# A change to a kernel

A Trainium2 kernel in raw Bass. Each change is traced through the code before it is run; then its result is given, and at the end why.

## The inputs

From the reference program:

~~~python
kernel_name = 'mk_early_fusion_d4_tok_img768_r4_f5456f'
~~~

The reference program's inputs, by name, type and shape:

~~~text
x: float32 [16, 1, 256, 256]
txt: float32 [16, 128, 192]
L0_tok_w: float32 [192, 1024]
L0_tok_b: float32 [192]
L0_attn_Wq: float32 [192, 192]
L0_attn_Wk: float32 [192, 192]
L0_attn_Wv: float32 [192, 192]
L0_ffn_router_w: float32 [8, 192]
L0_ffn_Wg: float32 [8, 768, 192]
L0_ffn_Wu: float32 [8, 768, 192]
L0_ffn_Wd: float32 [8, 192, 768]
L1_attn_Wqkv: float32 [576, 192]
L1_attn_Wproj: float32 [192, 192]
L1_attn_bproj: float32 [192]
L1_attn_s_q: float32 []
L1_attn_s_k: float32 []
L1_attn_s_v: float32 []
L1_attn_s_attn: float32 []
L1_attn_s_after: float32 []
L1_ffn_Wr: float32 [16, 192]
L1_ffn_W1: float32 [16, 192, 768]
L1_ffn_b1: float32 [16, 768]
L1_ffn_W2: float32 [16, 768, 192]
L1_ffn_b2: float32 [16, 192]
L2_attn_W_qkv: float32 [192, 576]
L2_attn_W_proj: float32 [192, 192]
L2_attn_b_proj: float32 [192]
L2_attn_gamma: float32 [192]
L2_attn_beta: float32 [192]
L2_attn_random_features: float32 [64, 16]
L2_ffn_weights_in: float32 [21, 192]
L2_ffn_weights_out: float32 [21, 192]
L3_attn_w_qkv: float32 [576, 192]
L3_attn_w_proj: float32 [192, 192]
L3_attn_b_proj: float32 [192]
L3_ffn_phi: float32 [64, 16, 192]
L3_ffn_ln_g: float32 [64, 192]
L3_ffn_ln_b: float32 [64, 192]
L3_ffn_w1: float32 [64, 192, 384]
L3_ffn_b1: float32 [64, 384]
L3_ffn_w2: float32 [64, 384, 192]
L3_ffn_b2: float32 [64, 192]
~~~

## The kernel

This version passes the check below. Parts that the changes do not touch are left out, as marked.

~~~python
from contextlib import ExitStack
import numpy as np
import concourse.bass as bass
from concourse import mybir
F32 = mybir.dt.float32
BF16 = mybir.dt.bfloat16
I32 = mybir.dt.int32
U32 = mybir.dt.uint32
ALU = mybir.AluOpType
ACT = mybir.ActivationFunctionType
AXX = mybir.AxisListType.X
B, N, D = 16, 192, 192
H2 = 96
TILES = 2 * B
T = B * N
LANES = 2
TURNS = B // LANES
HEADS, DH = 12, 16
GROUPS = 3
ROUND = 12582912.0
EPS = 1e-5
def ds(start, size):
    return bass.ds(start, size)
class Core:
    def __init__(self, nc, ctx):
        self.nc, self.ctx, self.sems = nc, ctx, []
        self.h = self.sb("h", [H2, TILES, D])
        self.cent = self.sb("cent", [H2, TILES, D])
# ... lines 29 to 31 left out
    def sb(self, name, shape, dt=F32, ctx=None):
        return (ctx or self.ctx).enter_context(self.nc.sbuf_tensor(name, shape, dt))
    def ps(self, name, shape, ctx, dt=F32):
        return ctx.enter_context(self.nc.psum_tensor(name, shape, dt))
# ... lines 36 to 46 left out
def embed(k, patchesT, tok_wT, tok_b, txt, visits):
    nc, h = k.nc, k.h
    PF, PT = 1024, 64
    FC = PF // 128
# ... lines 51 to 53 left out
        bias = k.sb("tok_bias", [1, D], ctx=ctx)
        zeros = k.sb("tok_zeros", [128, 8 * D], ctx=ctx)
# ... lines 56 to 60 left out
        src = patchesT.rearrange("(c p) t -> p c t", p=128)
# ... lines 62 to 111 left out
def norm_stats(k, name, src=None):
# ... lines 113 to 116 left out
        both, apart, squares, spread, within, var, std, warm = (
            k.sb(f"{name}_{x}", [H2, TILES], ctx=ctx) for x in ("both", "apart", "squares", "spread", "within", "var", "std", "warm"))
# ... lines 119 to 146 left out
def normed_rows(k, out, b):
    for t in range(2):
        at = ds(b * 2 + t, 1)
        last = k.nc.vector.tensor_scalar(out[:, t:t + 1, :], k.h[:, at, :], k.mean[:, at], k.rstd[:, at],
                                         ALU.subtract, ALU.mult)
    return last
def turn(pe, k, out, rows):
    for dh in range(2):
        for th in range(2):
            last = pe.transpose(out[:, dh * N + th * H2:dh * N + th * H2 + H2],
                                rows[:, th, dh * H2:dh * H2 + H2], k.ident[0:H2, 0:H2])
    return last
def split2(x):
    return x.rearrange("p (a n) -> p a n", a=2)
# ... lines 161 to 163 left out
        wq, wk, wv = (k.sb(f"a0_w{x}", [H2, 2, D], ctx=ctx) for x in "qkv")
        def lanes(name, shape, dt=F32):
            return [k.sb(f"a0_{name}{u}", shape, dt, ctx=ctx) for u in range(LANES)]
        rows, xT, qT, kT, v = (lanes(x, [H2, 2, D]) for x in ("rows", "xT", "qT", "kT", "v"))
        prob, probT = (lanes(x, [H2, 2, N]) for x in ("prob", "probT"))
        nmax, psum_, den, rden = (lanes(x, [H2, 2]) for x in ("nmax", "psum", "den", "rden"))
        bank = [[k.ps(f"a0_bank{u}{j}", [128, 512], ctx) for j in range(4)] for u in range(LANES)]
        S = {x: k.sem(f"a0_{x}") for x in (
            "w_in", "rows", "turned", "xT", "qkv", "qT", "kT", "v", "scores", "nmax", "prob", "probs_turned",
            "probT", "out", "den", "rden", "added")}
# ... lines 174 to 241 left out
                    nc.vector.tensor_copy(kT[u][:], view(u, 2)).then_inc(S["kT"], 1)
# ... lines 243 to 248 left out
                    nc.vector.tensor_scalar(den[u][:], psum_[u][:], float(D) ** 0.5, None, ALU.mult).then_inc(S["den"], 1)
# ... lines 250 to 260 left out
FC = FF // 128
# ... lines 262 to 270 left out
        rows = [k.sb(f"{name}_rows{u}", [H2, 2, D], ctx=ctx) for u in range(SCORE_LANES)]
        xT = [k.sb(f"{name}_xT{u}", [H2, 2, D], ctx=ctx) for u in range(SCORE_LANES)]
        pT = [k.ps(f"{name}_pT{u}", [128, 512], ctx) for u in range(SCORE_LANES)]
        pL = [p[0:H2, 2 * D:2 * D + 2 * E] for p in pT]
        w_in, rowed, turned, copied, kept, scored, logged, added = (
            k.sem(f"{name}_{x}") for x in ("w_in", "rowed", "turned", "copied", "kept", "scored", "logged", "row_added"))
# ... lines 277 to 341 left out
        gap, e, den, rden = (small(x) for x in ("gap", "e", "den", "rden"))
# ... lines 343 to 348 left out
        before = k.ps(f"{name}_before", [128, 512], ctx)
        total = k.ps(f"{name}_total", [128, 512], ctx)
        step, counted, to_exp, exped, masked, summed = (
            k.sem(f"{name}_{x}") for x in ("step", "counted", "to_exp", "exped", "masked", "summed"))
# ... lines 353 to 453 left out
def add_expert_biases(k, name, gate, b2, E, on_gpsimd=None):
    nc, h = k.nc, k.h
    with ExitStack() as ctx:
        w = k.sb(f"{name}_b2", [E, D], ctx=ctx)
        rows = [k.sb(f"{name}_g{u}", [H2, 2, E], ctx=ctx) for u in range(ML)]
# ... lines 459 to 461 left out
        w_in, rowed, turned, copied, summed = (k.sem(f"{name}_g{x}") for x in ("w_in", "rowed", "turned", "copied", "summed"))
# ... lines 463 to 515 left out
def experts(k, name, visits, answers, expert_of, E, w_in1, w_in2, w_down, b1):
# ... lines 517 to 520 left out
    with ExitStack() as ctx:
# ... lines 522 to 525 left out
        bias = None if gated else two("b1_", [128, FC])
        rows, xT = two("vrows", [128, RC, D]), two("vxT", [H2, 2, ROWS])
# ... lines 528 to 532 left out
        loaded = [k.sem(f"{name}_loaded{r}") for r in range(2)]
# ... lines 534 to 536 left out
        turned, copied, lifted, gates, hidden, lowered, outed = (
            k.sem(f"{name}_v{x}") for x in ("turned", "copied", "lifted", "gates", "hidden", "lowered", "outed"))
# ... lines 539 to 575 left out
            def step(i, ahead):
                for r in range(2):
                    n = i * 2 + r
                    pe.wait_ge(loaded[r], (i + 1) * 32)
                    pe.wait_ge(copied, n + 1)
                    for j in range(FC):
                        pe.wait_ge(hidden, (n + 2) * FC + j + 1)
                        for a, w in enumerate((w1, w2) if gated else (w1,)):
                            for d in range(2):
                                last = pe.matmul(pg[j % 3][:, a * ROWS:(a + 1) * ROWS], w[r][:, d, j * 128:(j + 1) * 128],
                                                 xT[r][:, d, :], start=(d == 0), stop=(d == 1))
                        last.then_inc(lifted, 1)
                if ahead:
                    for r in range(2):
                        turn_rows(i + 1, r)
                for r in range(2):
                    n = i * 2 + r
                    pe.wait_ge(down_loaded[r], i * 16 + 16)
                    pe.wait_ge(hidden, (n + 3) * FC + 3)
                    pe.wait_ge(outed, n + 1)
                    for c in range(RC):
                        for j in range(FC):
                            last = pe.matmul(po[r][:, c * D:c * D + D], hid[r][:, j, c * 128:c * 128 + 128],
                                             wd[r][:, j, :], start=(j == 0), stop=(j == FC - 1))
                    last.then_inc(lowered, 1)
# ... lines 601 to 604 left out
        def _(act):
# ... lines 606 to 609 left out
            def step(i, ahead):
                for r in range(2):
                    n = i * 2 + r
                    for j in range(FC):
                        act.wait_ge(lifted, (n + 2) * FC + j + 1)
                        if gated:
                            act.wait_ge(hidden, (n + 2) * FC + j + 2)
                            nc.scalar.activation(silu[j % 2][:], pg[j % 3][:, 0:ROWS], ACT.Silu).then_inc(gates, 1)
                        else:
                            nc.scalar.activation(hid[r][:, j, :], pg[j % 3][:, 0:ROWS], ACT.Gelu,
                                                 bias=bias[r][:, j:j + 1]).then_inc(hidden, 1)
                if ahead:
                    keep_turned(i + 1)
                for r in range(2):
                    act.wait_ge(outed, 2 + i * 2 + r + 1)
                    act.dma_start(answers[ds((i * 2 + r) * ROWS, ROWS), :].rearrange("(c p) d -> p c d", p=128),
                                  out[r][:]).then_inc(stored[r], 16)
# ... lines 627 to 648 left out
def collect(k, name, answers, wts, place_of, parts=4):
    nc, h = k.nc, k.h
    with ExitStack() as ctx:
        got = [k.sb(f"{name}_got{r}", [H2, TILES, D], ctx=ctx) for r in range(2)]
        come = [k.sem(f"{name}_come{p}") for p in range(parts)]
        scaled, added = k.sem(f"{name}_scaled"), k.sem(f"{name}_added")
# ... lines 655 to 691 left out
PAD = GROUPS * 128
VA = DH + 1
def thirds(bank):
    return bank[:].rearrange("p b (a n) -> p (b a) n", n=256)[:, 0:GROUPS, 0:N]
def times_turned(pe, out, turned_rows, w):
    for t in range(2):
        for d in range(2):
            last = pe.matmul(out[:, t, :], turned_rows[:, d, t * H2:t * H2 + H2], w[:, d, :],
                             start=(d == 0), stop=(d == 1))
    return last
def attention1(k, wqk_src, wv_src, wproj_src, bias_src, steps_src):
# ... lines 703 to 705 left out
    with ExitStack() as ctx:
        def one(name, shape, dt=F32):
            return k.sb(f"a1_{name}", shape, dt, ctx=ctx)
        def ring(n, name, shape, dt=F32):
            return [one(f"{name}{r}", shape, dt) for r in range(n)]
        wqk, wv, wp, bias = one("wqk", [H2, 2, 2 * PAD]), one("wv", [H2, 2, D]), one("wp", [128, GROUPS, D]), one("bias", [H2, D])
        s = one("s", [128, 5])
        inv, fac = one("inv", [128, 5]), one("fac", [128, 4])
        rows, xT = one("rows", [H2, 2, D]), one("xT", [H2, 2, D])
# ... lines 715 to 717 left out
        at_s, at_c, at = ring(A_RING, "at_s", [H2, 2 * N]), ring(L_RING, "at_c", [H2, 2 * N]), ring(L_RING, "at", [H2, 2 * N], BF16)
# ... lines 719 to 723 left out
        S = {x: k.sem(f"a1_{x}") for x in (
            "loaded", "cleared", "consts", "biased", "rows", "turned", "xT", "v_in", "v_scaled", "v_clipped", "v",
            "qk_in", "qk_scaled", "qk_clipped", "qk", "scores", "at_scaled", "at_clipped", "at", "weighed",
            "o_scaled", "o_clipped", "o", "projected", "added")}
        block = ctx.enter_context(nc.Block())
        both = split2(turns[0:H2, 0:2 * D])
        def all_steps(engine, step):
            step(0, 0, True, False, True)
            with engine.Fori(0, (B - 4) // 2) as i:
                step(i * 2 + 1, 1, True, True, True)
                step(i * 2 + 2, 0, True, True, True)
            step(B - 3, 1, True, True, True)
            step(B - 2, 0, True, True, True)
            step(B - 1, 1, True, True, False)
            step(B, 0, False, True, False)
# ... lines 739 to 757 left out
        def _(pe):
# ... lines 759 to 772 left out
            def step(n, u, front, back, ahead):
                if front:
                    pe.wait_ge(S["qk"], n + 1)
                for hd in range(HEADS):
# ... lines 777 to 782 left out
                    if ahead and hd == 0:
                        pe.wait_ge(S["rows"], n + 2)
                        if back:
                            pe.wait_ge(S["added"], n)
                        pe.wait_ge(S["v_scaled"], n + 1)
                        turn(pe, k, turns[0:H2], rows).then_inc(S["turned"], 1)
                    if ahead and 2 <= hd < 2 + 2 * GROUPS:
# ... lines 790 to 792 left out
                        if hd == 1 + 2 * GROUPS:
                            last.then_inc(S["qk_in"], 1)
                            times_turned(pe, both, xT, wv).then_inc(S["v_in"], 1)
                    if front and hd in (7, 11):
                        pe.wait_ge(S["at"], n * HEADS + hd - 3)
                        if back and hd == 7:
                            pe.wait_ge(S["o_scaled"], n)
# ... lines 800 to 806 stand in the diff
                        for t in range(2):
                            for g in range(GROUPS):
                                last = pe.matmul(both[:, t, :], o[:, g, t * H2:t * H2 + H2], wp[:, g, :],
                                                 start=(g == 0), stop=(g == GROUPS - 1))
                        last.then_inc(S["projected"], 1)
                if front:
                    pe.wait_ge(S["at"], n * HEADS + HEADS)
                    weigh(u, GROUPS - 1)
            pe.wait_ge(S["loaded"], 80)
            pe.wait_ge(S["rows"], 1)
            turn(pe, k, turns[0:H2], rows).then_inc(S["turned"], 1)
# ... lines 818 to 822 left out
            times_turned(pe, both, xT, wv).then_inc(S["v_in"], 1)
            all_steps(pe, step)
        @block.scalar
        def _(act):
            def keep_x(n):
                act.wait_ge(S["turned"], n + 1)
                nc.scalar.activation(xT[:], both, ACT.Copy).then_inc(S["xT"], 1)
# ... lines 830 to 837 left out
            def step(n, u, front, back, ahead):
                for hd in range(HEADS):
                    if front:
                        act.wait_ge(S["scores"], n * HEADS + hd + 1)
                        act.wait_ge(S["at_clipped"], n * HEADS + hd + 1)
                        nc.scalar.activation(at_s[hd % A_RING][:], s_bank[0:H2, hd % S_RING, 0:2 * N], ACT.Relu,
                                             scale=fac[0:H2, 1:2]).then_inc(S["at_scaled"], 1)
                    if ahead and hd == 0:
                        keep_x(n + 1)
                    if back and hd == 2:
                        act.wait_ge(S["weighed"], 2 + n * GROUPS)
                        nc.scalar.activation(o_s[:], thirds(o_bank), ACT.Identity, scale=fac[:, 3:4]).then_inc(S["o_scaled"], 1)
                    if ahead and hd == 8:
                        scale_qk(n + 1)
                        scale_v(n + 1)
# ... lines 853 to 858 left out
        def _(dve):
# ... lines 860 to 863 left out
            def clip_qk(n):
                dve.wait_ge(S["qk_scaled"], n + 1)
                clipped(qk_c[:], qk_s[:]).then_inc(S["qk_clipped"], 1)
# ... lines 867 to 869 left out
            def round_v(n, u):
                dve.wait_ge(S["v_clipped"], n + 1)
                rounded(v[u][:, :, :, 0:DH], v_c[:].rearrange("p t (h e) -> p t h e", h=HEADS)).then_inc(S["v"], 1)
            def round_qk(n, u):
# ... lines 874 to 878 left out
                last.then_inc(S["qk"], 1)
            def unshift(n, u, hd):
                dve.wait_ge(S["at_clipped"], A_RING + n * HEADS + hd + 1)
                r = (HEADS * u + hd) % L_RING
                nc.vector.tensor_scalar(at[r][:], at_c[r][:], ROUND, None, ALU.subtract).then_inc(S["at"], 1)
# ... lines 884 to 889 stand in the diff
                        dve.wait_ge(S["at_scaled"], S_RING + n * HEADS + hd + 1)
                        nc.vector.tensor_scalar(at_c[(HEADS * u + hd) % L_RING][:], at_s[hd % A_RING][:], TOP, ROUND,
# ... lines 892 to 894 left out
                    if back and hd == 4:
                        dve.wait_ge(S["o_scaled"], n)
                        clipped(o_c[:], o_s[:]).then_inc(S["o_clipped"], 1)
                    if ahead and hd == 6 and (not isinstance(n, int) or n < B - 2):
                        dve.wait_ge(S["turned"], n + 2)
                        normed_rows(k, rows, n + 2).then_inc(S["rows"], 1)
                    if back and hd == 5:
# ... lines 902 to 909 stand in the diff
                if ahead:
                    clip_v(n + 1)
                if back:
                    dve.wait_ge(S["projected"], n)
                    dve.wait_ge(S["biased"], n)
                    hb = h[:, ds(n * 2 - 2, 2), :]
                    nc.vector.scalar_tensor_tensor(out=hb, in0=both, scalar=s[0:H2, 4:5], in1=hb,
                                                   op0=ALU.mult, op1=ALU.add).then_inc(S["added"], 1)
                if ahead:
                    round_v(n + 1, w)
            dve.wait_ge(S["loaded"], 80)
            for c, (of, ahead) in enumerate((("weighed", 2), ("at_scaled", S_RING), ("at_clipped", A_RING), ("added", 1))):
                nc.vector.memset(o_c[:, 0, c:c + 1], 0.0).then_inc(S[of], ahead)
            nc.vector.reciprocal(inv[:], s[:]).then_inc(S["consts"], 1)
            dve.wait_ge(S["consts"], 1)
            nc.vector.tensor_scalar(fac[:, 0:1], s[:, 0:1], s[:, 1:2], DH ** -0.5 / N, ALU.mult, ALU.mult)
# ... lines 926 to 929 left out
            normed_rows(k, rows, 0).then_inc(S["rows"], 1)
# ... lines 931 to 936 left out
def attention3(k, wqk_src, wv_src, wproj_src):
# ... lines 938 to 940 left out
    with ExitStack() as ctx:
        wqk = k.sb("a3_wqk", [H2, 2, 2 * PAD], ctx=ctx)
        wv = k.sb("a3_wv", [H2, 2, D], ctx=ctx)
        wp = k.sb("a3_wp", [128, GROUPS, D], ctx=ctx)
        def two(name, shape):
            return [k.sb(f"a3_{name}{u}", shape, ctx=ctx) for u in range(2)]
        rows, xT = two("rows", [H2, 2, D]), two("xT", [H2, 2, D])
# ... lines 948 to 954 left out
        raw, rden, oT = (k.sb(f"a3_{x}", [128, GROUPS, N], ctx=ctx) for x in ("raw", "rden", "oT"))
# ... lines 956 to 959 left out
        S = {x: k.sem(f"a3_{x}") for x in (
            "loaded", "cleared", "preset", "rows", "turned", "xT", "q_in", "k_in", "v_in", "q", "k", "v", "scores", "low",
            "low_turned", "q_low", "scoresT", "prob", "out", "raw", "spread", "rden", "oT", "projected", "added")}
        block = ctx.enter_context(nc.Block())
        both = split2(turns[0:H2, 0:2 * D])
        def all_steps(engine, step):
            step(0, 0, True, False, False, True)
            step(1, 1, True, True, False, True)
            with engine.Fori(0, (B - 4) // 2) as i:
                step(i * 2 + 2, 0, True, True, True, True)
                step(i * 2 + 3, 1, True, True, True, True)
            step(B - 2, 0, True, True, True, True)
            step(B - 1, 1, True, True, True, False)
            step(B, 0, False, True, True, False)
            step(B + 1, 1, False, False, True, False)
# ... lines 975 to 1081 left out
        def _(act):
# ... lines 1083 to 1085 left out
            def keep_kv(n, u):
                act.wait_ge(S["k_in"], n + 1)
                for j in range(4):
                    at = slice(32 * j, 32 * j + 32)
                    nc.scalar.activation(k_head[u][at, 3 * j:3 * j + 3, :], thirds(t_bank)[at], ACT.Identity,
                                         bias=seventeenth[at, :]).then_inc(S["k"], 1)
# ... lines 1092 to 1095 left out
            def step(n, u, front, back, late, ahead):
                w = 1 - u
                for hd in range(HEADS):
                    if back:
                        act.wait_ge(S["scoresT"], (n - 1) * HEADS + hd + 1)
                        nc.scalar.activation(probT[hd % P_RING][:], t_bank[0:H2, hd % T_RING, 0:2 * N], ACT.Exp,
                                             scale=SCALE).then_inc(S["prob"], 1)
                    if ahead and hd == 6:
                        keep_x(n + 1, w)
                if back:
                    act.wait_ge(S["out"], n)
                    nc.scalar.activation(raw[:], thirds(o_bank), ACT.Copy).then_inc(S["raw"], 1)
                if ahead:
                    keep_kv(n + 1, w)
# ... lines 1110 to 1115 left out
        def _(dve):
# ... lines 1117 to 1119 left out
            def step(n, u, front, back, late, ahead):
                w = 1 - u
                if ahead:
                    normed_rows(k, rows[w], n + 1).then_inc(S["rows"], 1)
                for hd in range(HEADS):
                    if front:
                        dve.wait_ge(S["scores"], n * HEADS + hd + 1)
                        nc.vector.tensor_reduce(low[:, :, hd % 3 * 4 + hd // 3, DH], split2(s_bank[0:H2, hd % S_RING, 0:2 * N]),
                                                AXX, ALU.max, negate=True).then_inc(S["low"], 1)
                    if late and hd == 5:
                        dve.wait_ge(S["projected"], n - 1)
                        hb = h[:, ds(n * 2 - 4, 2), :]
                        nc.vector.tensor_tensor(hb, both, hb, ALU.add).then_inc(S["added"], 1)
                if front:
                    dve.wait_ge(S["low_turned"], n + 1)
                    nc.vector.tensor_tensor(q_low[:], q[:], s_bank[:, :, 0:N], ALU.add).then_inc(S["q_low"], 1)
                if ahead:
                    keep_q(n + 1)
                if back:
                    dve.wait_ge(S["spread"], n)
                    nc.vector.reciprocal(rden[:], thirds(o_bank)).then_inc(S["rden"], 1)
                    dve.wait_ge(S["rden"], n)
                    nc.vector.tensor_tensor(oT[:], raw[:], rden[:], ALU.mult).then_inc(S["oT"], 1)
            nc.vector.tensor_reduce(seventeenth[:], k.ident[:, DH:128:32], AXX, ALU.add).then_inc(S["preset"], 1)
            nc.vector.tensor_copy(pick[:].rearrange("p (j e) -> p j e", e=32),
                                  k.ident[:, DH:128:32].unsqueeze(2).broadcast_to([128, 4, 32])).then_inc(S["preset"], 1)
            dve.wait_ge(S["preset"], 4)
            normed_rows(k, rows[0], 0).then_inc(S["rows"], 1)
            keep_q(0)
            all_steps(dve, step)
# ... lines 1150 to 1302 stand in the diff
        gamma = k.sb("gamma", [H2, D], ctx=ctx)
        beta = k.sb("beta", [H2, D], ctx=ctx)
        scaled = k.sb("an_scaled", [H2, TILES, D], ctx=ctx)
        loaded, scaled_, moved, grown = (k.sem(f"an_{x}") for x in ("loaded", "scaled_up", "moved", "grown"))
# ... lines 1307 to 1309 left out
        def _(sp):
            sp.dma_start(gamma[:], gamma_src.broadcast_to([H2, D])).then_inc(loaded, 16)
            sp.dma_start(beta[:], beta_src.broadcast_to([H2, D])).then_inc(loaded, 16)
        @block.gpsimd
        def _(pool):
            pool.wait_ge(loaded, 32)
# ... lines 1316 to 1339 left out
def walk_tree(k, logits, coeff):
    nc = k.nc
    LAST = NODES - 1
    with ExitStack() as ctx:
# ... lines 1344 to 1347 left out
        step, gelued = k.sem("tree_step"), k.sem("tree_gelued")
# ... lines 1349 to 1353 left out
        def _(dve):
# ... lines 1355 to 1364 left out
            first, level = 0, 0
            while first <= LAST:
# ... lines 1367 to 1383 left out
                first, level = 2 * first + 1, level + 1
# ... lines 1385 to 1403 left out
RING = 4
XA = D + 1
def slots_prepare(k, phiT, xnT, phi, token_low):
    nc = k.nc
    EPS_PHI = 1e-6
    with ExitStack() as ctx:
        sq = k.sb("sp_sq", [H2, 2, SLOTS], ctx=ctx)
        norm, root, scale = (k.sb(f"sp_{x}", [H2, 2, PER], ctx=ctx) for x in ("norm", "root", "scale"))
        rows = [k.sb(f"sp_rows{u}", [H2, 2, D], ctx=ctx) for u in range(LANES)]
        xT = [k.sb(f"sp_xT{u}", [H2, 2, D], ctx=ctx) for u in range(LANES)]
        low = [k.sb(f"sp_low{u}", [H2, 2], ctx=ctx) for u in range(LANES)]
        bank = [k.ps(f"sp_bank{u}", [128, 4, 512], ctx) for u in range(LANES)]
        S = {x: k.sem(f"sp_{x}") for x in ("loaded", "squared", "normed", "step", "rooted", "scaled", "ones", "rows",
                                          "turned", "xT", "kept", "logits", "low", "spread", "spread_kept")}
# ... lines 1418 to 1466 left out
            nc.vector.tensor_reduce(scale[:], sq[:].rearrange("c a (n p) -> c a p n", p=PER), AXX, ALU.add).then_inc(S["step"], 1)
# ... lines 1468 to 1488 left out
def slots_ffn(k, a):
    nc, h, cent = k.nc, k.h, k.cent
    with ExitStack() as ctx:
# ... lines 1492 to 1495 left out
        def lanes(name, shape, n=SL):
            return [k.sb(f"s_{name}{u}", shape, ctx=ctx) for u in range(n)]
# ... lines 1498 to 1508 left out
        xT = lanes("xT", [H2, 2, N])
# ... lines 1510 to 1516 left out
        rows = [y[0:H2, :, 0:D] for y in ys]
        bank = [k.ps(f"s_bank{u}", [128, 2, 512], ctx) for u in range(SL)]
        S = {x: k.sem(f"s_{x}") for x in (
            "small", "ones", "cleared", "quarter", "xT", "rows", "logits", "slot_low", "c_shifted", "dispT", "disp_turned",
            "disp", "slots", "step", "aggr", "var", "rstd", "normed", "normed_turned", "rowsT",
            "affine", "lifted", "hid", "lowered", "outT", "yT", "comb", "y_turned", "ys", "summed",
            "added", "finish")}
        loaded = [k.sem(f"s_loaded{r}") for r in range(RING)]
        block = ctx.enter_context(nc.Block())
        def pair(u, j, rows=128, n=N):
# ... lines 1527 to 1548 left out
                        nc.gpsimd.tensor_copy(xT[u][:], xnT[:, :, ds((i * SL + u) * N, N)]).then_inc(S["xT"], 1)
# ... lines 1550 to 1633 left out
        def _(act):
            act.wait_ge(S["small"], 64)
            act.wait_ge(S["ones"], SL)
            with act.Fori(0, QUARTERS) as q:
                nc.scalar.activation(warm[:], half[:, 0:1], ACT.Exp)
                with act.Fori(0, B // SL) as i:
                    for u in range(SL):
                        n = q * B + i * SL + u
                        act.wait_ge(S["c_shifted"], n + 1)
                        for c in range(QC):
                            last = nc.scalar.activation(dispT[u][:, c, :], pair(u, 0)[:, c, :], ACT.Exp,
                                                        bias=slot_low[u][:, c:c + 1], accum_out=ssum[u][:, c:c + 1])
# ... lines 1646 to 1757 left out
                        nc.vector.tensor_tensor(total[:, at], total[:, at], got[:, :, D], ALU.add).then_inc(S["added"], 1)
# ... lines 1759 to 1772 left out
def build(nc, a, out, stages=99, inject=None):
    with ExitStack() as ctx:
        k = Core(nc, ctx)
        rows = tiles_of(16) * ROWS
        visits = nc.dram_tensor("visits", (rows, D), F32, kind="Internal").ap()
        steps = [
# ... lines 1779 to 1782 left out
            lambda: moe(k, "f0", 8, visits, a["L0_ffn_router_wT"], a["L0_ffn_WgT"], a["L0_ffn_WuT"], a["L0_ffn_WdT"], None, None),
            lambda: norm_stats(k, "n2"),
            lambda: attention1(k, a["L1_attn_WqkT"], a["L1_attn_WvT"], a["L1_attn_WprojT"], a["L1_attn_bproj"], a["L1_attn_steps"]),
# ... lines 1786 to 1792 stand in the diff
            lambda: tree_ffn(k, a["L2_ffn_weights_inT"], a["L2_ffn_weights_out"]),
            lambda: norm_stats(k, "n7"),
            lambda: attention3(k, a["L3_attn_WqkT"], a["L3_attn_WvT"], a["L3_attn_WprojT"]),
# ... lines 1796 to 1800 left out
        for step in steps[:stages]:
# ... lines 1802 to 1810 left out
def layout(x):
# ... lines 1812 to 1828 left out
    def padded(w):
        z = np.zeros((2 * HEADS, 32, D), w.dtype)
        z[:, 0:DH] = w.reshape(2 * HEADS, DH, D)
        return z.reshape(2 * PAD, D).T
    for at, qkv, proj in (("L1_attn", "Wqkv", "Wproj"), ("L3_attn", "w_qkv", "w_proj")):
        w = x[f"{at}_{qkv}"]
        a[f"{at}_WqkT"] = padded(w[0:2 * D].reshape(2, 4, GROUPS, DH, D).transpose(0, 2, 1, 3, 4).reshape(2 * D, D))
        a[f"{at}_WvT"] = w[2 * D:].T
        w = np.zeros((HEADS, 32, D), x[f"{at}_{proj}"].dtype)
        w[:, 0:DH] = x[f"{at}_{proj}"].T.reshape(HEADS, DH, D)
        if at == "L3_attn":
            w[0, DH] = x["L3_attn_b_proj"]
        a[f"{at}_WprojT"] = w.reshape(HEADS * 32, D)
    a["L1_attn_bproj"] = x["L1_attn_bproj"].reshape(1, D)
    a["L2_attn_Wqkv"], a["L2_attn_Wproj"] = x["L2_attn_W_qkv"], x["L2_attn_W_proj"]
# ... lines 1844 to 1854 stand in the diff
    for n in ("w1", "w2"):
        a[n] = x[f"L3_ffn_{n}"]
    for n, c in (("ln_g", H2), ("ln_b", H2), ("b1", 128), ("b2", H2)):
        w = x[f"L3_ffn_{n}"]
        a[n] = w.reshape(EXPERTS3, -1, c).transpose(2, 1, 0)
    a["L1_attn_steps"] = np.stack([x[f"L1_attn_{n}"] for n in ("s_q", "s_k", "s_v", "s_attn", "s_after")]).reshape(1, 5)
    return {n: np.ascontiguousarray(v) for n, v in a.items()}
def kernel(**inputs):
# ... lines 1863 to 1866 left out
    aps = {n: nc.dram_tensor(f"in_{n}", v.shape, mybir.dt.from_np(v.dtype), kind="ExternalInput").ap()
# ... lines 1868 to 1872 left out
~~~

## The check

Each version is built for the chip and then run in the instruction-level simulator with its race detector on. The run must end, and the outputs must be finite and agree with the reference within bounds. A version can fail by a data race, a semaphore race, a deadlock, NaN or inf, wrong values, a read of memory that it has not written, or a refusal by the build. The simulator fills memory that was never written with NaN and refuses most reads of bytes that still belong to an earlier tile.

## Change 1, to the kernel above

~~~diff
--- before.py
+++ after.py
@@ -800,7 +800,7 @@
                         if hd == 7:
                             pe.wait_ge(S["v"], n + 1)
                         weigh(u, (hd - 7) // 4)
-                    if back and hd == 9:
+                    if back and hd == 10:
                         pe.wait_ge(S["o"], n)
                         if ahead:
                             pe.wait_ge(S["v_scaled"], n + 2)
@@ -884,6 +884,8 @@
             def step(n, u, front, back, ahead):
                 w = 1 - u
                 for hd in range(HEADS):
+                    if ahead and hd == 9:
+                        clip_qk(n + 1)
                     if front:
                         if hd % 4 == 0:
                             dve.wait_ge(S["weighed"], n * GROUPS + hd // 4 + 1)
@@ -902,8 +904,6 @@
                         dve.wait_ge(S["o_clipped"], n)
                         rounded(o[:], o_c[:]).then_inc(S["o"], 1)
                     if ahead and hd == 9:
-                        clip_qk(n + 1)
-                    if ahead and hd == 10:
                         round_qk(n + 1, w)
                 if front:
                     unshift(n, u, HEADS - 1)
@@ -1150,153 +1150,179 @@
 FEATURES = 64
 HALF_HEADS = HEADS // 2
 PAIRS = HEADS // 2
-def attention2(k, wqkv_src, feat_src, wproj_src, bias_src):
+def attention2(k, wqkv_src, feat_src, halves_src, wproj_src, bias_src):
     nc, cent = k.nc, k.cent
     EPS_N = 1e-6 * FEATURES
     with ExitStack() as ctx:
-        w = k.sb("a2_w", [H2, 2, 3 * D], ctx=ctx)
-        wp = k.sb("a2_wp", [H2, 2, D], ctx=ctx)
-        bias = k.sb("a2_bias", [H2, D], ctx=ctx)
-        feat = k.sb("a2_feat", [H2, HALF_HEADS * FEATURES], ctx=ctx)
-        less = k.sb("a2_less", [H2, HALF_HEADS * FEATURES], ctx=ctx)
-        def lanes(name, shape, dt=F32):
-            return [k.sb(f"a2_{name}{u}", shape, dt, ctx=ctx) for u in range(LANES)]
-        rows, xT, qT, kT, q2, k2 = (lanes(x, [H2, 2, D]) for x in ("rows", "xT", "qT", "kT", "q2", "k2"))
-        v = lanes("v", [H2, 2, HEADS, VA])
-        qp = lanes("qp", [128, PAIRS, N])
-        kp = lanes("kp", [H2, 2, HEADS * FEATURES])
-        kv = lanes("kv", [128, PAIRS, 2 * VA])
-        den, rden = lanes("den", [H2, 2, HEADS]), lanes("rden", [H2, 2, HEADS])
-        o, oT, y = lanes("o", [H2, 2, D]), lanes("oT", [H2, 2, D]), lanes("y", [H2, 2, D])
-        bank = [k.ps(f"a2_bank{u}", [128, 4, 512], ctx) for u in range(LANES)]
+        def one(name, shape):
+            return k.sb(f"a2_{name}", shape, ctx=ctx)
+        w, wp, bias = one("w", [H2, 2, 3 * D]), one("wp", [H2, 2, D]), one("bias", [H2, D])
+        feat, minus_half = one("feat", [128, HALF_HEADS * FEATURES]), one("minus_half", [H2, 32])
+        rows, xT, v = one("rows", [H2, 2, D]), one("xT", [H2, 2, D]), one("v", [H2, 2, HEADS, VA])
+        qk, squares = one("qk", [128, 2, 2, N]), one("squares", [H2, 2, 2, N])
+        qp, kp = one("qp", [128, PAIRS, N]), one("kp", [H2, 2, HEADS * FEATURES])
+        kv = one("kv", [128, PAIRS, 2 * VA])
+        den, rden = one("den", [H2, 2, HEADS]), one("rden", [H2, 2, HEADS])
+        o, oT = one("o", [H2, 2, D]), one("oT", [H2, 2, D])
+        front = k.ps("a2_front", [128, 6, 512], ctx)
+        back = k.ps("a2_back", [128, 2, 512], ctx)
         S = {x: k.sem(f"a2_{x}") for x in (
-            "loaded", "preset", "rows", "turned", "xT", "qkv", "copied", "q_feat", "qp", "k_feat", "kp", "kv_sums",
-            "kv", "out", "den", "rden", "o", "o_turned", "oT", "projected", "y")}
+            "loaded", "preset", "rows", "based", "turned", "xT", "qkv", "squares", "v", "lengths", "lengths_kept",
+            "q_feat", "qp", "k_feat", "kp", "kv_sums", "kv", "out", "den", "rden", "o", "o_turned", "oT", "projected", "added")}
         block = ctx.enter_context(nc.Block())
-        def both(u, j):
-            return split2(bank[u][0:H2, j, 0:2 * D])
-        def sums(u):
-            return bank[u][0:H2, 1, 0:2 * HEADS * VA].rearrange("p (t h e) -> p t h e", t=2, h=HEADS)
+        def both(bank, j):
+            return split2(bank[0:H2, j, 0:2 * D])
+        sums = back[0:H2, 1, 0:2 * HEADS * VA].rearrange("p (t h e) -> p t h e", t=2, h=HEADS)
+        def all_steps(engine, step):
+            step(0, True, False, True)
+            with engine.Fori(0, B - 2) as i:
+                step(i + 1, True, True, True)
+            step(B - 1, True, True, False)
+            step(B, False, True, False)
         @block.sync
         def _(sp):
             sp.dma_start(w[:], halves(wqkv_src)).then_inc(S["loaded"], 16)
             sp.dma_start(wp[:], halves(wproj_src)).then_inc(S["loaded"], 16)
             sp.dma_start(bias[:], bias_src.broadcast_to([H2, D])).then_inc(S["loaded"], 16)
-            sp.dma_start(feat[:], feat_src[0]).then_inc(S["loaded"], 16)
-            sp.dma_start(less[:], feat_src[1]).then_inc(S["loaded"], 16)
+            sp.dma_start(feat[:], feat_src).then_inc(S["loaded"], 16)
+            sp.dma_start(minus_half[:], halves_src).then_inc(S["loaded"], 16)
         @block.gpsimd
         def _(pool):
-            for u in range(LANES):
-                nc.gpsimd.memset(v[u][:], 1.0).then_inc(S["preset"], 1)
-                nc.gpsimd.memset(kv[u][:], 0.0).then_inc(S["preset"], 1)
+            nc.gpsimd.memset(v[:], 1.0).then_inc(S["preset"], 1)
+            nc.gpsimd.memset(kv[:], 0.0).then_inc(S["preset"], 1)
+            pool.wait_ge(S["loaded"], 80)
+            with pool.Fori(0, B) as n:
+                pool.wait_ge(S["rows"], n + 1)
+                nc.gpsimd.tensor_tensor(cent[:, ds(n * 2, 2), :], rows[:], bias[:].unsqueeze(1).broadcast_to([H2, 2, D]),
+                                        ALU.add).then_inc(S["based"], 1)
         @block.tensor
         def _(pe):
-            pe.wait_ge(S["loaded"], 80)
-            with pe.Fori(0, TURNS) as i:
-                for u in range(LANES):
-                    pe.wait_ge(S["rows"], i * LANES + u + 1)
-                    turn(pe, k, bank[u][0:H2, 0, :], rows[u]).then_inc(S["turned"], 1)
-                for u in range(LANES):
-                    pe.wait_ge(S["xT"], i * LANES + u + 1)
+            def step(n, first, second, ahead):
+                pe.wait_ge(S["kp"], n + 1)
+                if first:
+                    pe.wait_ge(S["rows"], n + 1)
+                    turn(pe, k, front[0:H2, 3, :], rows).then_inc(S["turned"], 1)
+                if second:
+                    pe.wait_ge(S["v"], n)
+                    for pair in range(PAIRS):
+                        for m in range(2):
+                            last = pe.matmul(back[:, 0, pair * 2 * VA:(pair + 1) * 2 * VA],
+                                             kp[:, m, pair * 128:pair * 128 + 128],
+                                             v[:, m, 2 * pair:2 * pair + 2, :].rearrange("p h e -> p (h e)"),
+                                             start=(m == 0), stop=(m == 1))
+                    last.then_inc(S["kv_sums"], 1)
+                if first:
+                    pe.wait_ge(S["xT"], n + 1)
                     for j in range(2):
                         for e in range(2):
                             for d in range(2):
                                 c = j * D + e * H2
-                                pe.matmul(both(u, j)[:, e, :], w[:, d, c:c + H2], xT[u][:, d, :],
+                                pe.matmul(both(front, j)[:, e, :], w[:, d, c:c + H2], xT[:, d, :],
                                           start=(d == 0), stop=(d == 1))
-                    times_turned(pe, both(u, 2), xT[u], w[:, :, 2 * D:3 * D]).then_inc(S["qkv"], 1)
-                for u in range(LANES):
-                    pe.wait_ge(S["copied"], i * LANES + u + 1)
-                    for pair in range(PAIRS):
-                        e, c = pair // 3, pair % 3 * 128
-                        out = bank[u][:, pair // 2, pair % 2 * N:pair % 2 * N + N]
-                        pe.matmul(out, feat[:, c:c + 128], qT[u][:, e, :], start=True, stop=False)
-                        last = pe.matmul(out, less[:, c:c + 128], q2[u][:, e, :], start=False, stop=True)
-                    last.then_inc(S["q_feat"], 1)
-                for u in range(LANES):
-                    pe.wait_ge(S["qp"], i * LANES + u + 1)
-                    for t in range(2):
-                        for e in range(2):
-                            out = bank[u][0:H2, 2 * t + e, 0:384]
-                            pe.matmul(out, kT[u][:, e, t * H2:t * H2 + H2], feat[:], start=True, stop=False)
-                            last = pe.matmul(out, k2[u][:, e, t * H2:t * H2 + H2], less[:], start=False, stop=True)
-                    last.then_inc(S["k_feat"], 1)
-                for u in range(LANES):
-                    pe.wait_ge(S["kp"], i * LANES + u + 1)
-                    for pair in range(PAIRS):
-                        for m in range(2):
-                            last = pe.matmul(bank[u][:, 0, pair * 2 * VA:(pair + 1) * 2 * VA],
-                                             kp[u][:, m, pair * 128:pair * 128 + 128],
-                                             v[u][:, m, 2 * pair:2 * pair + 2, :].rearrange("p h e -> p (h e)"),
-                                             start=(m == 0), stop=(m == 1))
-                    last.then_inc(S["kv_sums"], 1)
-                for u in range(LANES):
-                    pe.wait_ge(S["kv"], i * LANES + u + 1)
+                    times_turned(pe, both(front, 2), xT, w[:, :, 2 * D:3 * D]).then_inc(S["qkv"], 1)
+                if second:
+                    pe.wait_ge(S["kv"], n)
+                    pe.wait_ge(S["added"], n)
                     for t in range(2):
                         for pair in range(PAIRS):
                             c = (t * PAIRS + pair) * 2 * VA
-                            last = pe.matmul(bank[u][0:H2, 1, c:c + 2 * VA], qp[u][:, pair, t * H2:t * H2 + H2],
-                                             kv[u][:, pair, :], start=True, stop=True)
+                            last = pe.matmul(back[0:H2, 1, c:c + 2 * VA], qp[:, pair, t * H2:t * H2 + H2],
+                                             kv[:, pair, :], start=True, stop=True)
                     last.then_inc(S["out"], 1)
-                for u in range(LANES):
-                    pe.wait_ge(S["o"], i * LANES + u + 1)
-                    turn(pe, k, bank[u][0:H2, 2, :], o[u]).then_inc(S["o_turned"], 1)
-                for u in range(LANES):
-                    pe.wait_ge(S["oT"], i * LANES + u + 1)
-                    times_turned(pe, both(u, 3), oT[u], wp).then_inc(S["projected"], 1)
+                if first:
+                    pe.wait_ge(S["squares"], n + 1)
+                    for j in range(2):
+                        for e in range(2):
+                            last = pe.matmul(front[H2:128, 4 + j, e * N:e * N + N], minus_half[:], squares[:, j, e, :],
+                                             start=True, stop=True)
+                    last.then_inc(S["lengths"], 1)
+                if second:
+                    pe.wait_ge(S["o"], n)
+                    turn(pe, k, back[0:H2, 0, :], o).then_inc(S["o_turned"], 1)
+                if first:
+                    pe.wait_ge(S["lengths_kept"], n + 1)
+                    for pair in range(PAIRS):
+                        last = pe.matmul(front[:, 3 + pair // 2, pair % 2 * N:pair % 2 * N + N],
+                                         feat[:, pair % 3 * 128:pair % 3 * 128 + 128], qk[:, 0, pair // 3, :],
+                                         start=True, stop=True)
+                    last.then_inc(S["q_feat"], 1)
+                    pe.wait_ge(S["v"], n + 1)
+                    for t in range(2):
+                        for e in range(2):
+                            if 2 * t + e == 3:
+                                pe.wait_ge(S["qp"], n + 1)
+                            last = pe.matmul(front[0:H2, 2 * t + e, 0:384], qk[:, 1, e, t * H2:t * H2 + H2], feat[:],
+                                             start=True, stop=True)
+                    last.then_inc(S["k_feat"], 1)
+                if second:
+                    pe.wait_ge(S["oT"], n)
+                    times_turned(pe, both(back, 1), oT, wp).then_inc(S["projected"], 1)
+            pe.wait_ge(S["loaded"], 80)
+            all_steps(pe, step)
         @block.scalar
         def _(act):
-            act.wait_ge(S["preset"], 2 * LANES)
-            with act.Fori(0, TURNS) as i:
-                for u in range(LANES):
-                    act.wait_ge(S["turned"], i * LANES + u + 1)
-                    nc.scalar.activation(xT[u][:], both(u, 0), ACT.Copy).then_inc(S["xT"], 1)
-                for u in range(LANES):
-                    act.wait_ge(S["qkv"], i * LANES + u + 1)
-                    nc.scalar.activation(qT[u][:], both(u, 0), ACT.Copy)
-                    nc.scalar.activation(kT[u][:], both(u, 1), ACT.Copy)
-                    nc.scalar.activation(q2[u][:], both(u, 0), ACT.Square)
-                    nc.scalar.activation(k2[u][:], both(u, 1), ACT.Square)
-                    nc.scalar.activation(v[u][:, :, :, 0:DH], both(u, 2).rearrange("p t (h e) -> p t h e", h=HEADS),
-                                         ACT.Copy).then_inc(S["copied"], 1)
-                for u in range(LANES):
-                    act.wait_ge(S["q_feat"], i * LANES + u + 1)
-                    nc.scalar.activation(qp[u][:].rearrange("p (b a) n -> p b (a n)", a=2),
-                                         bank[u][:, 0:3, 0:2 * N], ACT.Exp).then_inc(S["qp"], 1)
-                for u in range(LANES):
-                    act.wait_ge(S["k_feat"], i * LANES + u + 1)
-                    nc.scalar.activation(kp[u][:].rearrange("p t (e n) -> p (t e) n", e=2),
-                                         bank[u][0:H2, :, 0:384], ACT.Exp).then_inc(S["kp"], 1)
-                for u in range(LANES):
-                    act.wait_ge(S["o_turned"], i * LANES + u + 1)
-                    nc.scalar.activation(oT[u][:], both(u, 2), ACT.Copy).then_inc(S["oT"], 1)
+            def step(n, first, second, ahead):
+                if first:
+                    act.wait_ge(S["turned"], n + 1)
+                    nc.scalar.activation(xT[:], both(front, 3), ACT.Copy).then_inc(S["xT"], 1)
+                    act.wait_ge(S["qkv"], n + 1)
+                    q_and_k = front[0:H2, 0:2, 0:2 * D]
+                    nc.scalar.activation(squares[:].rearrange("p j e n -> p j (e n)"), q_and_k, ACT.Square)
+                    nc.scalar.activation(qk[0:H2].rearrange("p j e n -> p j (e n)"), q_and_k, ACT.Copy).then_inc(S["squares"], 1)
+                if second:
+                    act.wait_ge(S["o_turned"], n)
+                    nc.scalar.activation(oT[:], both(back, 0), ACT.Copy).then_inc(S["oT"], 1)
+                if first:
+                    act.wait_ge(S["q_feat"], n + 1)
+                    nc.scalar.activation(qp[:].rearrange("p (b a) n -> p b (a n)", a=2),
+                                         front[:, 3:6, 0:2 * N], ACT.Exp).then_inc(S["qp"], 1)
+                    act.wait_ge(S["k_feat"], n + 1)
+                    nc.scalar.activation(kp[:].rearrange("p t (e n) -> p (t e) n", e=2),
+                                         front[0:H2, 0:4, 0:384], ACT.Exp).then_inc(S["kp"], 1)
+            act.wait_ge(S["preset"], 4)
+            nc.scalar.activation(rden[:, 0, :], den[:, 0, :], ACT.Exp).then_inc(S["rden"], 1)
+            all_steps(act, step)
         @block.vector
         def _(dve):
-            dve.wait_ge(S["preset"], 2 * LANES)
-            with dve.Fori(0, TURNS) as i:
-                for u in range(LANES):
-                    normed_rows(k, rows[u], i * LANES + u).then_inc(S["rows"], 1)
-                for u in range(LANES):
-                    dve.wait_ge(S["kv_sums"], i * LANES + u + 1)
-                    src = bank[u][:, 0, 0:PAIRS * 2 * VA].rearrange("p (a e) -> p a e", a=PAIRS)
-                    nc.vector.tensor_copy(kv[u][0:64, :, 0:VA], src[0:64, :, 0:VA])
-                    nc.vector.tensor_copy(kv[u][64:128, :, VA:2 * VA], src[64:128, :, VA:2 * VA]).then_inc(S["kv"], 1)
-                for u in range(LANES):
-                    dve.wait_ge(S["out"], i * LANES + u + 1)
-                    nc.vector.tensor_scalar(den[u][:], sums(u)[:, :, :, DH], EPS_N, None, ALU.add).then_inc(S["den"], 1)
-                    dve.wait_ge(S["den"], i * LANES + u + 1)
-                    nc.vector.reciprocal(rden[u][:], den[u][:]).then_inc(S["rden"], 1)
-                    dve.wait_ge(S["rden"], i * LANES + u + 1)
-                    nc.vector.tensor_tensor(o[u][:].rearrange("p t (h e) -> p t h e", h=HEADS),
-                                            sums(u)[:, :, :, 0:DH],
-                                            rden[u][:].unsqueeze(3).broadcast_to([H2, 2, HEADS, DH]),
+            def step(n, first, second, ahead):
+                if second:
+                    dve.wait_ge(S["kv_sums"], n)
+                    src = back[:, 0, 0:PAIRS * 2 * VA].rearrange("p (a e) -> p a e", a=PAIRS)
+                    nc.vector.tensor_copy(kv[0:64, :, 0:VA], src[0:64, :, 0:VA])
+                    nc.vector.tensor_copy(kv[64:128, :, VA:2 * VA], src[64:128, :, VA:2 * VA]).then_inc(S["kv"], 1)
+                if first:
+                    dve.wait_ge(S["qkv"], n + 1)
+                    nc.vector.tensor_copy(v[:, :, :, 0:DH], both(front, 2).rearrange("p t (h e) -> p t h e", h=HEADS)
+                                          ).then_inc(S["v"], 1)
+                if second:
+                    dve.wait_ge(S["out"], n)
+                    nc.vector.tensor_scalar(den[:], sums[:, :, :, DH], EPS_N, None, ALU.add).then_inc(S["den"], 1)
+                    dve.wait_ge(S["den"], n)
+                    nc.vector.reciprocal(rden[:], den[:]).then_inc(S["rden"], 1)
+                    dve.wait_ge(S["rden"], n + 1)
+                    nc.vector.tensor_tensor(o[:].rearrange("p t (h e) -> p t h e", h=HEADS), sums[:, :, :, 0:DH],
+                                            rden[:].unsqueeze(3).broadcast_to([H2, 2, HEADS, DH]),
                                             ALU.mult).then_inc(S["o"], 1)
-                for u in range(LANES):
-                    dve.wait_ge(S["projected"], i * LANES + u + 1)
-                    nc.vector.tensor_tensor(y[u][:], both(u, 3), rows[u][:], ALU.add).then_inc(S["y"], 1)
-                    dve.wait_ge(S["y"], i * LANES + u + 1)
-                    nc.vector.tensor_tensor(cent[:, ds((i * LANES + u) * 2, 2), :], y[u][:],
-                                            bias[:].unsqueeze(1).broadcast_to([H2, 2, D]), ALU.add)
+                if first:
+                    dve.wait_ge(S["lengths"], n + 1)
+                    nc.vector.tensor_copy(qk[H2:128].rearrange("p j e n -> p j (e n)"), front[H2:128, 4:6, 0:2 * N]
+                                          ).then_inc(S["lengths_kept"], 1)
+                if ahead:
+                    dve.wait_ge(S["based"], n + 1)
+                    normed_rows(k, rows, n + 1).then_inc(S["rows"], 1)
+                if second:
+                    dve.wait_ge(S["projected"], n)
+                    dve.wait_ge(S["based"], n)
+                    at = cent[:, ds(n * 2 - 2, 2), :]
+                    nc.vector.tensor_tensor(at, at, both(back, 1), ALU.add).then_inc(S["added"], 1)
+            nc.vector.memset(den[:], 0.0).then_inc(S["preset"], 1)
+            nc.vector.memset(rden[:], 0.0).then_inc(S["preset"], 1)
+            dve.wait_ge(S["preset"], 4)
+            nc.vector.memset(o[:, 0, 0:1], 0.0).then_inc(S["kp"], 1)
+            nc.vector.memset(o[:, 0, 1:2], 0.0).then_inc(S["added"], 1)
+            normed_rows(k, rows, 0).then_inc(S["rows"], 1)
+            dve.wait_ge(S["rden"], 1)
+            all_steps(dve, step)
 def add_normed(k, gamma_src, beta_src, parts=4):
     nc, h, cent = k.nc, k.h, k.cent
     with ExitStack() as ctx:
@@ -1786,7 +1812,7 @@
             lambda: norm_stats(k, "n3"),
             lambda: moe(k, "f1", 16, visits, a["L1_ffn_WrT"], a["L1_ffn_W1"], None, a["L1_ffn_W2"], a["L1_ffn_b1"], a["L1_ffn_b2"]),
             lambda: norm_stats(k, "n4"),
-            lambda: attention2(k, a["L2_attn_Wqkv"], a["L2_attn_features"], a["L2_attn_Wproj"], a["L2_attn_b_proj"]),
+            lambda: attention2(k, a["L2_attn_Wqkv"], a["L2_attn_features"], a["L2_attn_minus_half"], a["L2_attn_Wproj"], a["L2_attn_b_proj"]),
             lambda: norm_stats(k, "n5", src=k.cent),
             lambda: add_normed(k, a["L2_attn_gamma"], a["L2_attn_beta"]),
             lambda: norm_stats(k, "n6"),
@@ -1844,11 +1870,14 @@
     for n in ("b_proj", "gamma", "beta"):
         a[f"L2_attn_{n}"] = x[f"L2_attn_{n}"].reshape(1, D)
     f = x["L2_attn_random_features"]
-    blocks = np.zeros((2, HALF_HEADS, DH, HALF_HEADS, FEATURES), f.dtype)
+    blocks = np.zeros((128, HALF_HEADS, FEATURES), f.dtype)
+    minus_half = np.zeros((HALF_HEADS, DH, 32), f.dtype)
     for n in range(HALF_HEADS):
-        blocks[0, n, :, n, :] = f.T
-        blocks[1, n, :, n, :] = -0.5
-    a["L2_attn_features"] = blocks.reshape(2, H2, HALF_HEADS * FEATURES)
+        blocks[n * DH:(n + 1) * DH, n] = f.T
+        blocks[H2 + n, n] = 1.0
+        minus_half[n, :, n] = -0.5
+    a["L2_attn_features"] = blocks.reshape(128, HALF_HEADS * FEATURES)
+    a["L2_attn_minus_half"] = minus_half.reshape(H2, 32)
     a["L2_ffn_weights_inT"] = x["L2_ffn_weights_in"].T
     a["L2_ffn_weights_out"] = x["L2_ffn_weights_out"]
     a["phiT"] = x["L3_ffn_phi"].transpose(2, 0, 1).reshape(D, SLOTS)
~~~

### Trace

1. Hunks in order.
- PE in `attention1`: the projection block into `both` (`turns`) moves from `hd == 9` to `hd == 10`.
- DVE in `attention1`: `clip_qk(n + 1)` moves ahead of the clip of head 9, and `round_qk` moves from hd 10 to hd 9.
- `attention2` is rewritten: single buffers, `front` (6 banks), `back` (2 banks), `qk` [128,2,2,192], `squares`, `minus_half`, and new semaphores `based`, `squares`, `v`, `lengths`, `lengths_kept`, `added`. Steps 0..16 overlap image n with image n-1.
- The `build` call gains one argument.
- `layout` gives `blocks` [128,6,64] and `minus_half` [6,16,32].

2. `attention1`, PE. Can waiting at hd 10 stop a cycle from resolving? `pe.wait_ge(S["o"], n)` needs DVE's rounding at hd 5, whose inputs come from act at hd 2. `S["v_scaled"], n + 2` needs act at hd 8, fed by `v_in`, which PE issues at hd 7. Both precede PE's hd 10. `projected` is awaited by DVE only after its head loop, and that loop needs nothing issued after the projection except the remaining scores, which PE still issues. As long as the following step has `ahead`, the next write of `both` is the turn, behind `S["added"], n`; in steps 15 and 16 it is the projection, behind `S["o"], n`, which DVE raises after the previous `added`. This closes.

3. `attention1`, DVE. `clip_qk(n+1)` waits `qk_scaled` n+2, from act at hd 8. Act needs score 8 and clips no later than 8, all done on DVE before its hd 9. PE's `at` wait at hd 7 is n*12+4, and DVE's unshifts are well past that. `qk_c` is rewritten behind that same `qk_scaled` wait: act's scaling follows `qk_in`, which PE issues after its wait on `S["qk"], n + 1`, raised by the previous `round_qk`. `round_qk(n+1, w)` targets lane w. DVE has by then seen `at_scaled` of image n, so PE has finished with the scores of image n-1. The body of `round_qk` is partly left out, but its printed call names the other lane. No fault appears.

4. `attention2`, start-up counts. Pool gives `preset` 2 and DVE 2; both waits ask for the full total of 4. Act then reads `den` (memset) and writes `rden`, raising `rden` to 1. DVE waits for 1 before its steps, so neither `den` nor `rden` is rewritten under act. Step 1's reciprocal makes 2, matching `S["rden"], n + 1`. Step 16 waits 17 = 1 + 16.
`kp` gets 1 from DVE. Could act's first increment meet `kp >= 1` instead? It needs `k_feat`, which PE issues after that wait, so it could not. Step 16 asks for 17 = 1 + 16. `added` starts at 1; PE at n=1 asks 1, and at n=2 asks 2, the result of step 1. `rows` is 1 + 15 = 16, exactly what PE and Pool ask at n=15. The loads are 5*16 = 80.

5. Step 0 by hand. PE passes `kp` 1 and `rows` 1, and turns into front bank 3; act copies `xT`. PE writes q, k, v to front banks 0, 1, 2. Act writes `squares`, then `qk[0:96]`; DVE writes `v`. PE passes `squares` 1 and writes lengths to partitions 96..127 of banks 4, 5. DVE copies them to `qk[96:128]`. `lengths_kept` 1 admits `q_feat` to banks 3..5. `v` 1 admits `k_feat` to banks 0..2, and `qp` 1 admits it to bank 3. Act writes `kp`, count 2. DVE passes `based` 1 and refills `rows`. The step completes.

6. Step 1, and a middle step 7, for a cycle. PE order: turn, kv_sums, qkv, out, lengths, o turn, q_feat, k_feat, projected. DVE order: kv, v, den/rden/o, lengths_kept, rows, added. Act order: xT, squares, oT, qp, kp. Does PE's wait on `o` before `q_feat` block act? Act asks for `o_turned` before `q_feat`, matching PE. DVE produces `o` before waiting for `lengths`, which PE issued before waiting for `o`. At n=7, `kv` 7 comes from DVE's current step and `added` 7 from step 6. No cycle arises. In step 15 no `rows` follow; in step 16 only the second half runs, on image 15.

7. Reuse of SBUF. `rows`: Pool's read is covered by `based` n+1; PE's turn is covered because DVE has waited `qkv` n+1, which follows `xT`, which follows `turned`. `v`: DVE waits `kv_sums` n before overwriting. `kp`: act waits `k_feat` n+1, after kv_sums in PE order. `kv`: DVE waits `kv_sums` n, and `out` of n-1 is earlier on PE. `qp`: act waits `q_feat` n+1, after `out`. The Trainium skill's TensorE page states that matmuls complete in program order, so these single increments cover the earlier reads. `qk` and `squares`: act has waited `k_feat` of the previous image; DVE waits `lengths` n+1, also later. `o` and `oT` are protected by `out` and `o_turned` respectively. The increment on the `qk` copy also covers the preceding `squares` activation, as the ScalarE queue is strict FIFO.

8. PSUM. 6 + 2 = 8 banks, the same as 2 lanes of 4. Could DVE's read of front bank 2 meet PE? PE writes banks 4 and 5 meanwhile, and `S["v"], n + 1` precedes `k_feat`. Could act reading banks 3..5 for `qp` meet it? PE writes 0..2 and stops at `if 2 * t + e == 3`. The next turn to bank 3 is behind `kp`. Back bank 0: the kv copy ends before `kv`, the turn follows; act's read ends before `oT`, and the next kv_sums follows. Back bank 1: `out` behind `added`; DVE's last read of `sums` precedes `o`, then `oT`, then the projection. By the PSUM page's bank × quadrant rule, no pair overlaps.

9. Operand legality. The lengths matmul has K=96, M=32, N=192, and output starts at partition 96, a legal column-tile start in the TensorE page. Moving 384 and 192 are within 512. `out` columns reach 12*34 = 408. Each start flag finds no open group in the bank: pairs finish before the next starts. Pool touches only `cent`, `rows`, `bias`, all SBUF. DVE's `added` has one PSUM input; so has the `o` product.

10. Values. `minus_half` gives row n = -0.5 times the sum of squares of head n within the half; rows 6..31 are zero. All 32 rows of `qk[96:128]` are written, so K=128 reads no NaN. `blocks[H2 + n, n] = 1.0` adds that length to the 64 features of head n; rows 102..127 are zero. This equals the former `less` product. q pairs use half `pair // 3` and feature columns `pair % 3 * 128`, as before. k banks 2t+e map to `(t e)`. `v` column 16 keeps its 1.0 and off-diagonal `kv` stays 0. Pool writes rows + bias to `cent` for image n; DVE adds the projection of image n-1 behind `S["based"], n`. Only the fp32 sum order changes.

11. Names and arguments. `halves_src` does not hide `halves`, and `step` uses `first, second`, so `front` and `back` stay tensors. The call passes six sources in order. `[128, 384]` and `[96, 32]` match their DMA targets.

12. Every suspicion closed. The riskiest access is the reuse of front banks 3..5 for turn, lengths, `q_feat` and the last `k_feat`, closed by `lengths_kept`, the `qp` wait and the `kp` wait at the step's head. The residual risk lies in the unseen `attention1` lines. The forecast is a pass.

Verdict before the run: it passes the check (chance of passing: 90 in 100).

### Result

The version passed the check.

## Why change 1 passed

A near version failed with a data race:

~~~text
RaceCondition: Single-core race (core 0)
READ(cent) without proper synchronization with prior op WRITE(cent) which is Pool instruction #342, but this READ is only synchronized with Pool instructions through #341.
Prior Instruction I-6218 :  PL TensorTensor out=[dt.float32@cent_set:R[Pool_tmp_6225][[6144, 96], [1, 384]]] in=[dt.float32@a2_rows_set:[[384, 96], [1, 384]], dt.float32@a2_bias_set:[[192, 96], [0, 2], [1, 192]]] op=AluOpType.add  update:S[a2_based]++1
[cut]
~~~

From that version to this one:

~~~diff
--- before.py
+++ after.py
@@ -1313,4 +1313,5 @@
                 if second:
                     dve.wait_ge(S["projected"], n)
+                    dve.wait_ge(S["based"], n)
                     at = cent[:, ds(n * 2 - 2, 2), :]
                     nc.vector.tensor_tensor(at, at, both(back, 1), ALU.add).then_inc(S["added"], 1)
~~~

The place most easily broken is `cent`, written first by Pool (rows plus bias, `S["based"]`) and then updated by DVE with `nc.vector.tensor_tensor(at, at, both(back, 1), ALU.add)`. In step n DVE updates image n-1, so it needs `based` ≥ n.

For n = 1..15 an earlier wait already gives this: step n-1 has `ahead` true and passed `dve.wait_ge(S["based"], n + 1)` with its own n, that is, the same count. Step 15 has no `ahead`, so nothing raises DVE's knowledge to 16. Step 16 then reads image 15. `projected` 16 follows from PE's use of `rows`, and says nothing of Pool's add, another reader of `rows`. Only `dve.wait_ge(S["based"], n)` orders that read.

The near version lacks exactly this line. Its message names a READ of `cent` against the Pool add that updates `a2_based`, Pool instruction #342, with synchronization only through #341: one Pool instruction short. The message prints no trip number; the drain step `step(B, False, True, False)` is the only printed trip that fits.

The deciding rule, from the message and the code, is that a read needs a wait covering the last write on the other engine. The other reuses close by the printed waits, such as `lengths_kept`, `qp` and `kp` for the front banks.

The trace in hindsight. The forecast was right. Step 10 decided it for `cent`, quoting "behind `S["based"], n`", though it did not show that this wait is indispensable only in step 16; step 12 ranked the front banks as riskier instead.

Step 11 is false: "The call passes six sources in order". The call passes five sources after `k`. Step 9 is also false where it says that Pool touches only `cent`, `rows` and `bias`: Pool also sets `v` and `kv` by `nc.gpsimd.memset`. Both are in SBUF, so its conclusion stands.

Step 7 lets the increment on the `qk` copy cover the `squares` activation "as the ScalarE queue is strict FIFO". The skill pages give queue order there, and the PSUM page says that an increment attached to an engine instruction fires on its completion. The simulator accepted it; no chip run is shown. Step 3 rests partly on left-out lines of `round_qk`. The pass settles, for the simulator, the absence of a deadlock and of wrong values.

To carry over. When a software-pipelined loop gets a drain step, check each cross-engine read in that last step for its own wait, since a wait under `if ahead` that covered earlier trips is no longer executed.
